# A change to a kernel

A Trainium2 kernel in raw Bass. Each change is traced through the code before it is run; then its result is given, and at the end why.

## The inputs

From the reference program:

~~~python
kernel_name = 'mk_gnn_preln_d4_gnn_r8_5c6352'
~~~

The reference program's inputs, by name, type and shape:

~~~text
x: float32 [3750, 256]
src: int32 [63750]
dst: int32 [63750]
edge_attr_64: float32 [63750, 64]
edge_type_8: int32 [63750]
L0_gnn_conv_weights: float32 [8, 4, 256, 64]
L0_gnn_attn_l: float32 [8, 4, 64]
L0_gnn_attn_r: float32 [8, 4, 64]
L0_gnn_h_bias: float32 [256]
L1_gnn_W: float32 [256, 10]
L1_gnn_bias: float32 [10]
L1_gnn_cluster_emb: float32 [10, 256]
L2_gnn_eps: float32 []
L2_gnn_ee_w1: float32 [64, 256]
L2_gnn_ee_b1: float32 [256]
L2_gnn_ee_w2: float32 [256, 256]
L2_gnn_ee_b2: float32 [256]
L2_gnn_w1: float32 [256, 1024]
L2_gnn_b1: float32 [1024]
L2_gnn_g1: float32 [1024]
L2_gnn_be1: float32 [1024]
L2_gnn_w2: float32 [1024, 1024]
L2_gnn_b2: float32 [1024]
L2_gnn_g2: float32 [1024]
L2_gnn_be2: float32 [1024]
L2_gnn_w3: float32 [1024, 256]
L2_gnn_b3: float32 [256]
L2_gnn_bn_g: float32 [256]
L2_gnn_bn_b: float32 [256]
L3_gnn_gamma: float32 [256]
L3_gnn_beta: float32 [256]
L3_gnn_W_l: float32 [256, 256]
L3_gnn_b_l: float32 [256]
L3_gnn_W_r: float32 [256, 256]
~~~

## The kernel

This version passes the check below. Parts that the changes do not touch are left out, as marked.

~~~python
from contextlib import ExitStack
import concourse.bass as bass
from concourse import mybir
P = 128
F32 = mybir.dt.float32
BF16 = mybir.dt.bfloat16
I32 = mybir.dt.int32
ALU = mybir.AluOpType
ACT = mybir.ActivationFunctionType
AX = mybir.AxisListType.X
DVE = mybir.EngineType.DVE
PE = mybir.EngineType.PE
BIG = 1e30
LN_EPS = 1e-5
class Steps:
    def __init__(self, eng, sem):
        self.eng, self.sem, self.n, self.u, self.per = eng, sem, 0, None, 0
    def __call__(self, ins):
        self.n += 1
        ins.then_inc(self.sem, 1)
        self.eng.wait_ge(self.sem, self.n if self.u is None else self.u * self.per + self.n)
    def enter(self, u, per):
        self.u, self.per, self.first = u, per, self.n
    def leave(self, trips):
        assert self.n - self.first == self.per, (self.n - self.first, self.per)
        self.n, self.u = self.first + trips * self.per, None
def gnn(nc, x, src, dst, edge_attr, edge_type, conv_w, attn_l, attn_r, h_bias, gcn_w, gcn_b, cluster,
        eps, ee_w1, ee_b1, ee_w2, ee_b2, w1, b1, g1, be1, w2, b2, g2, be2, w3, b3, bn_g, bn_b,
        gamma, beta, w_l, b_l, w_r, out):
    N, D = x.shape
    E = src.shape[0]
    R, H, _, DH = conv_w.shape
    RH = R * H
    K = gcn_w.shape[1]
    HID = w1.shape[1]
    ED = edge_attr.shape[1]
    KH = HID // P
    NT = -(-N // P)
    NJ = NT // 2
    NTAIL = N - (NT - 1) * P
    NPAD = NT * P
    LB, LT = 4, 125
    T = LB * LT
    IT = T // 10
    IL = IT // 2
    EFULL = E // P
    ETAIL = E - EFULL * P
    AW = NPAD + 40
    assert D == 2 * P and R * D == 2048 and NT % 2 == 0 and AW >= N + P and T * P >= E and EFULL == T - 2
    PAD_DST = 8000.0
    feat_d = nc.dram_tensor("feat_d", (NPAD, R * D), F32).ap()
    el_d = nc.dram_tensor("el_d", (NPAD, RH), F32).ap()
    y_d = nc.dram_tensor("y_d", (NPAD, K), F32).ap()
    h2_d = nc.dram_tensor("h2_d", (NPAD, D), F32).ap()
    h3_d = nc.dram_tensor("h3_d", (NPAD, D), F32).ap()
    rel_d = nc.dram_tensor("rel_d", (T * P,), BF16).ap()
    with ExitStack() as ctx:
        def sb(name, shape, dt=F32):
            return ctx.enter_context(nc.sbuf_tensor(name, shape, dt))
        def sem(name):
            return ctx.enter_context(nc.semaphore(name))
        PS = ctx.enter_context(nc.psum_tensor("PS", [P, 8, 512], F32))
        X = sb("X", [P, NT, D])
        ACC = sb("ACC", [P, 3, AW])
        HS = sb("HS", [P, 2, AW])
        SL = sb("SL", [P, 10, D])
        OHB = sb("OHB", [P, 1280])
        AL = sb("AL", [P, 2048])
        BG = sb("BG", [P, 15872])
        DREL = sb("DREL", [P, T + 5])
        IDXST = sb("IDXST", [P, T], I32)
        IDXS = sb("IDXS", [P, T], I32)
        BASE = sb("BASE", [1, T], I32)
        IX = sb("IX", [P, 2, 10], I32)
        IDENT = sb("IDENT", [P, P])
        IOTA = sb("IOTA", [P, P])
        IOTP = sb("IOTP", [P, 2])
        EPSC = sb("EPSC", [P, 1])
        W1A = sb("W1A", [ED + 1, D])
        EW2 = sb("EW2", [P, 2, D])
        GW = sb("GW", [P, 2, K])
        CE = sb("CE", [K, D])
        CW = sb("CW", [P, K])
        GB = sb("GB", [P, K])
        STAT = sb("STAT", [P, 2, 12])
        XST = sb("XST", [P, NT, 6])
        MV = sb("MV", [P, NT, 2])
        RS = sb("RS", [P, NT])
        NB = sb("NB", [P, NT])
        DG = sb("DG", [P, NT])
        COL = sb("COL", [P, 16])
        COL8 = sb("COL8", [P, 4, KH])
        SM = sb("SM", [P, 2, 8])
        YM = sb("YM", [P, 2, 8])
        REP = sb("REP", [LT, 2, LB, H])
        QEC = sb("QEC", [LT, 2, LB, H])
        QC = sb("QC", [LT, 4, LB])
        QI = sb("QI", [LT, 2, LB], I32)
        ALS = sb("ALS", [P, 2, 20])
        ONES = sb("ONES", [P, P])
        B2C, B1C, CSUM, CB2, SC2 = COL[:, 0:2], COL[:, 2:4], COL[:, 4:6], COL[:, 6:8], COL[:, 8:9]
        ACF = ACC[:, :, :].rearrange("p a n -> p (a n)")
        HSF = HS[:, :, :].rearrange("p a n -> p (a n)")
        SLF = SL[:, :, :].rearrange("p a n -> p (a n)")
        WALL = ACF[:, 0:4096].rearrange("p (c n) -> p c n", c=2)
        STAGE = ACF[:, 4096:8192].rearrange("p (i n) -> p i n", i=2)
        ATT = STAGE
        MF, MB, MFN, MBN = (ACF[0:LT, 8192 + 512 * i:8704 + 512 * i] for i in range(4))
        TF, STF = (ACF[0:LT, 10240 + 512 * i:10752 + 512 * i] for i in range(2))
        RELQ = ACF[0:LT, 11264:11520].bitcast(BF16)
        DI, SI, TI = (SLF[0:LT, 512 * i:512 * i + 512].bitcast(I32) for i in range(3))
        DF, SF = (SLF[0:LT, 1536 + 512 * i:2048 + 512 * i] for i in range(2))
        RELF = SLF[0:LT, 0:512]
        TM = HSF[:, 0:T * R].rearrange("p (t r) -> p t r", r=R)
        OHT = HSF[:, 4000:5280].bitcast(BF16).rearrange("p (h q e) -> p h q e", h=2, q=2)
        ELS = HSF[:, 6560:6560 + NT * RH].rearrange("p (t r) -> p t r", r=RH)
        EF, EB, EX = (HSF[0:LT, 2048 * i:2048 * i + 2048].rearrange("p (h n) -> p h n", h=H) for i in range(3))
        HT = BG[:, 0:2 * NPAD].rearrange("p (c n) -> p c n", c=2)
        SA = BG[:, 2 * NPAD:15872]
        ELA = SA[:, 0:T * H]
        FS, BS = (SA[0:LT, 5120 * i:5120 * i + 2048].rearrange("p (h n) -> p h n", h=H) for i in range(2))
        RB = SA[:, 6144:6784].bitcast(BF16).rearrange("p (h e) -> p h e", h=2)
        QR = SA[0:1, 6784:6784 + T].bitcast(I32)
        TMP = OHB[:, 0:10 * RH].rearrange("p (h n) -> p h n", h=2)
        ER = SA[:, 2048:2048 + NT * RH]
        ERB = ACF[:, 0:(NT + 1) * 3 * RH // 2].bitcast(BF16)
        AW_ = SA[:, 3072:3200].rearrange("p (c n) -> p c n", c=2)
        QE = QEC[:, :, :, :]
        ROWS = [HT[0:H, 0, 512 * i:512 * i + T + 1] for i in range(7)] + \
               [HT[0:H, 1, 512 * i:512 * i + T + 1] for i in range(7)]
        CF, CBK = ROWS[11:13]
        AR = OHB[:, 0:768].rearrange("p (i n) -> p i n", i=2)
        HR = OHB[:, 768:1280].rearrange("p (i n) -> p i n", i=2)
        HTR = BG[:, 15360:15872].rearrange("p (i c n) -> p i c n", i=2, c=2)
        HB = AL[:, 0:D]
        CSR = AL[:, D:2 * D].rearrange("p (c n) -> p c n", c=2)
        OH = OHB[:, :].rearrange("p (k n) -> p k n", k=10)
        EA = AL[:, 0:320].rearrange("p (k n) -> p k n", k=5)
        EAT = AL[0:ED + 1, 320:960].rearrange("p (k n) -> p k n", k=5)
        Y = AL[:, 960:960 + NT * K].rearrange("p (t k) -> p t k", k=K)
        HM = [BG[:, 15104:15616], AL[:, 1260:1772], BG[:, 15616:15872]]
        Z = AL[:, 1260:1260 + NT * K].rearrange("p (t k) -> p t k", k=K)
        ZM = AL[:, 1560:1560 + NT]
        SR = AL[:, 1590:1610].rearrange("p (i k) -> p i k", i=2)
        STR = AL[0:K, 1610:1866].rearrange("p (i n) -> p i n", i=2)
        W1S = BG[:, 0:2048].rearrange("p (c n) -> p c n", c=2)
        W2S = BG[:, 2048:10240].rearrange("p (c n) -> p c n", c=KH)
        W3S = BG[:, 10240:12288].rearrange("p (c n) -> p c n", c=KH)
        BR = [BG[:, 13312:14336], BG[:, 12288:13312]]
        SLOTS = [SL, BG[:, 10240:12800].rearrange("p (k n) -> p k n", k=10)]
        ELSL = SLF[:, 0:20 * H].rearrange("p (b k h) -> p b k h", b=2, k=10)
        B3R, GNR, BNR = (BG[:, 14336 + D * i:14336 + D * (i + 1)] for i in range(3))
        ZR = AL[:, :].rearrange("p (i n) -> p i n", i=2)
        H1T = SLF[:, 0:2048].rearrange("p (i c n) -> p i c n", i=2, c=KH)
        HIN = OHB[:, 0:512].rearrange("p (i c n) -> p i c n", i=2, c=2)
        H2R = OHB[:, 512:1024].rearrange("p (i n) -> p i n", i=2)
        WRAW = HSF[:, 0:1024].rearrange("p (w o n) -> p w o n", w=2, o=2)
        WLR = HSF[:, 1024:2048].rearrange("p (w c n) -> p w c n", w=2, c=2)
        HALL = BG[:, 0:NT * D].rearrange("p (t n) -> p t n", n=D)
        HR3 = AL[:, 0:2 * D].rearrange("p (i n) -> p i n", i=2)
        GMR, BTR, BLR = (HSF[:, 2048 + D * i:2048 + D * (i + 1)] for i in range(3))
        S = {}
        def s(name):
            if name not in S:
                S[name] = sem(name)
            return S[name]
        EDGE_ORDER = [[("sum", 0)], [("sum", 1), ("hidden", 0)], [("sum", 2)], [("sum", 3), ("hidden", 1)], [],
                      [("sum", 4), ("hidden", 2)], [("turn", 0)], [], [], []]
        gath = [sem(f"gathered{k}") for k in range(4)]
        def gathered(eng, g, w, b, h):
            eng.wait_ge(gath[2 * b + h], 5 * 16 * (IL * g + w + 1))
        def oh_count(g, u, h):
            return (2 * IT + 1) * (g - 1) + 2 * u + h + 1
        def mine(eng, ins, name, value):
            ins.then_inc(s(name), 1)
            eng.wait_ge(s(name), value)
        def pairs(eng, step=None, per=0):
            assert NJ % 3 == 0
            first = step.n if step else 0
            with eng.Fori(0, NJ // 3) as w:
                for b in range(3):
                    if step:
                        step.enter(3 * w + b, per)
                    yield 3 * w + b
                    if step:
                        assert step.n - first == per
                        step.n = first
            if step:
                step.n, step.u = first + NJ * per, None
        def rows_out(k, n):
            return 16 * (NJ * k + n + 1)
        def bc(ap, shape):
            return ap.broadcast_to(shape)
        def rows(d, t):
            return d[bass.ds(t * P, P), :]
        block = ctx.enter_context(nc.Block())
        @block.sync
        def _(sp):
            def load(dst_ap, src_ap, name):
                sp.dma_start(dst_ap, src_ap).then_inc(s(name), 16)
            def row(ap, n):
                return ap.partition_broadcast(n)
# ... lines 203 to 255 left out
            def edge_rows(par, u, last):
                sp.wait_ge(s("ea_used"), IT * par + u + 1)
                load(EA[:, 0:4, :], ea_even[:, bass.ds(5 * u, 4), par, :], "ea_in")
                if not last:
                    load(EA[:, 4:5, :], ea_even[:, bass.ds(5 * u + 4, 1), par, :], "ea_in")
                elif par == 0:
                    load(EA[0:ETAIL, 4, :], edge_attr[EFULL * P:E, :], "ea_in")
                else:
                    load(EA[:, 4, :], ea_even[:, 5 * u + 3, par, :], "ea_in")
            sp.wait_ge(s("f0_done"), NT + 2)
            with sp.Fori(0, IT - 1) as u:
                edge_rows(0, u, False)
            edge_rows(0, IT - 1, True)
            for j in pairs(sp):
                for i in range(2):
                    sp.wait_ge(s("n2_hr"), 2 * j + i + 1)
                    load(rows(h2_d, 2 * j + i), HR[:, i, :], f"rows_out{i}")
            with sp.Fori(0, IT - 1) as u:
                edge_rows(1, u, False)
            edge_rows(1, IT - 1, True)
# ... lines 276 to 282 left out
            for i in range(2):
                sp.wait_ge(s(f"m_y{i}"), NJ)
            for w, a in ((0, w_l), (1, w_r)):
                load(WRAW[:, w, :, :], a.rearrange("(o p) n -> p o n", p=P), "l3_in")
# ... lines 287 to 298 left out
            sp.wait_ge(s("o_ready"), NT)
            load(out[(NT - 1) * P:N, :], HR[0:NTAIL, 1, :], "rows_out1")
            for i in range(2):
                sp.wait_ge(s(f"rows_out{i}"), rows_out(2, NJ))
            sp.wait_ge(s("el_out"), 16)
            sp.wait_ge(s("y_out"), 16)
        @block.gpsimd
        def _(pool):
# ... lines 307 to 310 left out
            pool.iota(IOTA[:, :], pattern=[[1, P]], base=0, channel_multiplier=0,
                      allow_small_or_imprecise_dtypes=True).then_inc(s("const_ready"), 1)
            pool.iota(IOTP[:, :], pattern=[[P, 2]], base=0, channel_multiplier=1,
                      allow_small_or_imprecise_dtypes=True).then_inc(s("const_ready"), 1)
            def gather(g, table, width, idx):
                with pool.Fori(0, IL) as w:
                    step.enter(w, 2)
                    for b in range(2):
                        u = 2 * w + b
                        if g == 0:
                            pool.wait_ge(s("el_slots"), u + 1)
                        else:
                            pool.wait_ge(s("agg_ps"), T * (g - 1) + 10 * u + 10)
                        step(pool.tensor_copy(IX[:, b, :], idx[:, bass.ds(10 * u, 10)]))
                        pool.nop(nofuse=True)
                        for k in range(10):
                            pool.indirect_dma_start(
                                ELSL[:, b, k, :] if g == 0 else SLOTS[b][:, k, 0:width], None, table,
                                bass.IndirectOffsetOnAxis(ap=IX[:, b, k:k + 1], axis=0),
                            ).then_inc(gath[2 * b + k // 5], 16)
                    step.leave(IL)
            pool.wait_ge(s("idx_ready"), 2)
            pool.wait_ge(s("el_out"), 16)
            gather(0, el_d.rearrange("n (r h) -> (n r) h", r=R), H, IDXST)
            pool.wait_ge(s("el_slots"), IT + 2)
            pool.wait_ge(s("e_all"), 1)
            pool.memset(ACF[:, 0:8192], 0.0).then_inc(s("acc_zero"), 1)
            for i in range(2):
                pool.wait_ge(s(f"rows_out{i}"), rows_out(0, NJ))
            gather(1, feat_d.rearrange("n (r d) -> (n r) d", r=R), D, IDXST)
            pool.wait_ge(s("y_out"), 16)
            gather(2, y_d, K, IDXS)
            for i in range(2):
                pool.wait_ge(s(f"rows_out{i}"), rows_out(1, NJ))
            gather(3, h2_d, D, IDXS)
            for i in range(2):
                pool.wait_ge(s(f"m_y{i}"), NJ)
                pool.wait_ge(s(f"m_hin{i}"), NJ)
            pool.memset(ACC[:, 0:2, :], 0.0).then_inc(s("acc_zero"), 1)
            pool.wait_ge(s("h3_out"), 16 * (NT // 5))
            gather(4, h3_d, D, IDXS)
        @block.scalar
        def _(act):
            step = Steps(act, s("act_steps"))
            def rstd(l):
                act.wait_ge(s("norm_stats"), l + 1)
                act.activation(RS[:, :], MV[:, :, 1], ACT.Sqrt, bias=EPSC[:, 0:1]).then_inc(s("norm_sqrt"), 1)
                act.wait_ge(s("norm_scale"), l + 1)
            def norm_rows(l, used):
                rstd(l)
                for j in pairs(act):
                    for i in range(2):
                        t = 2 * j + i
                        for name, k, c in used:
                            act.wait_ge(s(name.format(i=i)), k(j, t))
                        act.activation(HR[:, i, :], X[:, bass.ds(t, 1), :], ACT.Relu, scale=RS[:, bass.ds(t, 1)],
                                       bias=NB[:, bass.ds(t, 1)]).then_inc(s(f"n{l}_hr"), 1)
            def norm_ring(l):
                rstd(l)
                for t in range(NT):
                    if t >= 10:
                        act.wait_ge(s(("n0_tp", "n1_used")[l]), t - 9)
                    act.activation(SL[:, t % 10, :], X[:, t, :], ACT.Relu, scale=RS[:, t:t + 1],
                                   bias=NB[:, t:t + 1]).then_inc(s(f"n{l}_hr"), 1)
            norm_ring(0)
            act.wait_ge(s("small_in"), 16 * 15)
            act.activation(B1C, B1C, ACT.Relu).then_inc(s("b1_relu"), 1)
            act.sem_inc(s("el_slots"), 2)
            with act.Fori(0, IL) as w:
                for b in range(2):
                    for h in range(2):
                        gathered(act, 0, w, b, h)
                    act.activation(ELA[:, bass.ds(10 * (2 * w + b) * H, 10 * H)].rearrange("p (k h) -> p k h", h=H),
                                   ELSL[:, b, :, :], ACT.Copy).then_inc(s("el_slots"), 1)
            act.wait_ge(s("e_ps"), 1)
            step(act.activation(EF, PS[0:LT, 0:H, 0:LB * P], ACT.Copy))
            act.activation(EB, PS[0:LT, 0:H, 0:LB * P], ACT.Copy).then_inc(s("e_sb"), 1)
            act.wait_ge(s("e_shift"), 1)
            act.activation(EX, EX, ACT.Exp).then_inc(s("e_exp"), 1)
            act.wait_ge(s("e_exp"), 1)
            act.activation(EF, EX, ACT.Copy).then_inc(s("x_sb"), 1)
            act.activation(EB, EX, ACT.Copy).then_inc(s("x_sb"), 1)
            act.wait_ge(s("alpha_ps"), 1)
            step(act.activation(AL[:, 0:T * H].rearrange("p (b t h) -> p b h t", b=LB, h=H),
                                PS[:, 0:LB, 0:LT * H].rearrange("p b (h t) -> p b h t", h=H), ACT.Copy))
            with act.Fori(0, IL) as w:
# ... lines 397 to 408 left out
                step.leave(IL)
            def take_columns(name, used, planes, parts):
                for j in pairs(act):
                    for i in range(2):
                        t = 2 * j + i
                        act.wait_ge(s(used), t + 1)
                        act.activation(AR[0:parts, i, 0:planes * P].rearrange("p (a n) -> p a n", a=planes),
                                       ACC[0:parts, 0:planes, bass.ds(t * P, P)], ACT.Copy).then_inc(s(name), 1)
            act.wait_ge(s("added"), T + 10)
            take_columns("f0_ar", "f0_tp", 3, P)
            act.wait_ge(s("f0_done"), NT + 2)
            act.activation(DG[:, :], DG[:, :], ACT.Sqrt, bias=1.0).then_inc(s("dg_sqrt"), 1)
            norm_ring(1)
            def edge_hidden(par):
                with act.Fori(0, IT) as u:
                    n = IT * par + u
                    act.wait_ge(s("ea_used"), n + 2)
                    act.activation(EAT[0:ED, 0:4, :], PS[0:ED, 2, :].rearrange("p (k n) -> p k n", k=4), ACT.Copy)
                    act.activation(EAT[0:ED, 4, :], PS[0:ED, 3, 0:P], ACT.Copy).then_inc(s("ea_t"), 1)
                    for q in range(3):
                        act.wait_ge(s("hid_ps"), 3 * n + q + 1)
                        act.activation(HM[q], PS[:, 4 + q, 0:512 if q < 2 else D], ACT.Relu).then_inc(s("hid_ready"), 1)
            edge_hidden(0)
            act.wait_ge(s("added"), 2 * T + 10)
            take_columns("f1_ar", "f1_tp", 1, K)
            act.wait_ge(s("z_shift"), 1)
            act.activation(Z, Z, ACT.Exp).then_inc(s("z_exp"), 1)
            act.wait_ge(s("z_soft"), 1)
            for j in pairs(act):
                for i in range(2):
                    t = 2 * j + i
                    act.wait_ge(s("g1_tp"), t + 1)
                    act.activation(SR[:, i, :], Z[:, bass.ds(t, 1), :], ACT.Copy).then_inc(s("g1_sr"), 1)
                for i in range(2):
                    t = 2 * j + i
                    act.wait_ge(s("g1_tp"), t + 3)
                    act.wait_ge(s("g1_mm"), t + 1)
                    act.activation(STR[:, i, :], PS[0:K, 2 + i, 0:P], ACT.Copy).then_inc(s("g1_st"), 1)
            norm_rows(2, [("n2_tp", lambda j, t: t + 1, 0), ("rows_out{i}", lambda j, t: rows_out(1, j), 0)])
            edge_hidden(1)
            def hidden_norm(i, j, l):
                n = 2 * j + l + 1
                act.wait_ge(s(f"m_var{i}"), n)
                act.activation(SM[:, i, 2:3], SM[:, i, 1:2], ACT.Sqrt, bias=EPSC[:, 0:1]).then_inc(s(f"m_sqrt{i}"), 1)
                act.wait_ge(s(f"m_scale{i}"), n)
                act.activation(ZR[:, i, :], ZR[:, i, :], ACT.Identity, scale=SM[:, i, 3:4],
                               bias=SM[:, i, 4:5]).then_inc(s(f"m_z{i}"), 1)
            def hidden_relu(i, j, l):
                act.wait_ge(s(f"m_t{i}"), 2 * j + l + 1)
                for c in range(KH):
                    last = act.activation(H1T[:, i, c, :], PS[:, 4 + 2 * i + c // 4, (c % 4) * P:(c % 4 + 1) * P],
                                          ACT.Relu, scale=COL8[:, 2 * l, c:c + 1], bias=COL8[:, 2 * l + 1, c:c + 1])
                last.then_inc(s(f"m_h{i}"), 1)
            def dense_pair(j, more):
# ... lines 463 to 471 left out
                for i in range(2):
                    act.wait_ge(s(f"y_var{i}"), j + 1)
                    act.activation(YM[:, i, 2:3], YM[:, i, 1:2], ACT.Sqrt, bias=EPSC[:, 0:1]).then_inc(s(f"y_sqrt{i}"), 1)
            hidden_norm(0, 0, 0)
            with act.Fori(0, NJ - 1) as j:
# ... lines 477 to 489 left out
            with act.Fori(0, NJ) as j:
                for i in range(2):
                    t = 2 * j + i
                    act.wait_ge(s("n3_tp"), t + 1)
                    act.activation(HR3[:, i, :], HALL[:, bass.ds(t, 1), :], ACT.Copy).then_inc(s("n3_hr"), 1)
        @block.tensor
        def _(pe):
            def turn(out_ap, in_ap, k):
                return pe.transpose(out_ap, in_ap, IDENT[0:k, 0:k])
            pe.sem_inc(s("agg_ps"), 20)
# ... lines 500 to 508 left out
            pe.wait_ge(s("prep_used"), 1)
            def norm_turn(l, t, i):
                pe.wait_ge(s(f"n{l}_hr"), t + 1)
                turn(PS[:, i, 0:P], HR[:, i, 0:P], P)
                turn(PS[:, i, P:D], HR[:, i, P:D], P).then_inc(s(f"n{l}_tp"), 1)
            def turn_ring(l, t):
                pe.wait_ge(s(f"n{l}_hr"), t + 1)
                if t >= 4:
                    pe.wait_ge(s(f"n{l}_ht"), t - 3)
                turn(PS[:, t % 4, 0:P], SL[:, t % 10, 0:P], P)
                turn(PS[:, t % 4, P:D], SL[:, t % 10, P:D], P).then_inc(s(f"n{l}_tp"), 1)
            pe.wait_ge(s("aw_ready"), 1)
            for t in range(NT + 2):
                if t < NT:
# ... lines 523 to 607 left out
                def net_turn(v, sums):
                    pe.wait_ge(s("ea_in"), 32 * (v + 1))
                    pe.wait_ge(s("hs_added"), sums + 1)
                    pe.nop(nofuse=True)
                    for kk in range(5):
                        last = turn(PS[0:ED, 2 + kk // 4, (kk % 4) * P:(kk % 4 + 1) * P], EA[:, kk, :], P)
                    last.then_inc(s("ea_used"), 1)
                def hidden(v, q):
                    pe.wait_ge(s("ea_t"), v + 1)
                    for kk in range(2 * q, min(2 * q + 2, 5)):
                        last = pe.matmul(PS[:, 4 + q, (kk % 2) * D:(kk % 2 + 1) * D], EAT[:, kk, :], W1A[:, :],
                                         start=True, stop=True)
                    last.then_inc(s("hid_ps"), 1)
                def hidden_sum(u, v, kk, more):
                    m = 5 * v + kk
                    pe.wait_ge(s("hid_ready"), 3 * v + kk // 2 + 1)
                    pe.wait_ge(s("oh_ready"), oh_count(g, u, (2 * kk + par) // 5))
                    if kk == 1 and more:
                        pe.wait_ge(s("ea_t"), v + 2)
                    pe.wait_ge(s("hs_added"), m + (1 if kk == 0 else 0))
                    for c in range(2):
                        o = (kk % 2) * D + c * P
                        last = pe.matmul(PS[:, 7 - 4 * (kk % 2), c * P:(c + 1) * P], HM[kk // 2][:, o:o + P],
                                         OH[:, 2 * kk + par, :], start=True, stop=True)
                    last.then_inc(s("hs_ps"), 1)
# ... lines 633 to 688 left out
            for j in pairs(pe):
                for i in range(2):
                    t = 2 * j + i
                    pe.wait_ge(s("f1_ar"), t + 1)
                    pe.wait_ge(s("f1_done"), t + 1)
                    pe.nop(nofuse=True)
                    turn(PS[:, i, 0:K], AR[0:K, i, 0:P], K).then_inc(s("f1_tp"), 1)
            pe.sem_inc(s("g1_tp"), 2)
            pe.sem_inc(s("g1_mm"), 2)
            for j in pairs(pe):
                for i in range(2):
                    t = 2 * j + i
                    pe.wait_ge(s("g1_sr"), t + 1)
                    pe.nop(nofuse=True)
                    turn(PS[0:K, 2 + i, 0:P], SR[:, i, :], P).then_inc(s("g1_tp"), 1)
                for i in range(2):
                    t = 2 * j + i
                    pe.wait_ge(s("g1_st"), t + 1)
                    pe.wait_ge(s("g1_done"), t + 1)
                    pe.matmul(PS[:, 4 + i, 0:D], STR[:, i, :], CE[:, :], start=True, stop=True)\
                        .then_inc(s("g1_mm"), 1)
            pe.sem_inc(s("n2_tp"), 2)
            for j in pairs(pe):
                for i in range(2):
                    pe.wait_ge(s("n2_done"), 2 * j + i + 1)
                    norm_turn(2, 2 * j + i, i)
            edge_sums(3, 2, par=1)
            pe.wait_ge(s("mlp_in"), 16 * 6)
            pe.wait_ge(s("added"), 3 * T + 10)
            pe.wait_ge(s("hs_added"), T + 1)
            def edge_part(i, j):
                for f in range(2):
                    for c in range(2):
                        last = pe.matmul(PS[:, 2 * i, f * P:(f + 1) * P], EW2[:, c, f * P:(f + 1) * P],
                                         HS[:, c, bass.ds((2 * j + i) * P, P)], start=(c == 0), stop=(c == 1))
                last.then_inc(s(f"m_ee{i}"), 1)
            def dense(i, lhs, w, banks, width, to):
                kc = w.shape[1]
                for q in banks:
                    for c in range(kc):
                        last = pe.matmul(PS[:, to + q, 0:width], lhs[:, i, c, :], w[:, c, q * width:(q + 1) * width],
                                         start=(c == 0), stop=(c == kc - 1))
                return last
            def dense1(i, j):
                pe.wait_ge(s(f"m_hin{i}"), j + 1)
                dense(i, HIN, W1S, range(2), 512, 2 * i).then_inc(s(f"m_ps{i}"), 1)
            def dense2(i, j, q):
                pe.wait_ge(s(f"m_h{i}"), 2 * j + 1)
                last = dense(i, H1T, W2S, [q], 512, 2 * i)
                if q == 1:
                    last.then_inc(s(f"m_ps{i}"), 1)
            def dense3(i, j):
                pe.wait_ge(s(f"m_h{i}"), 2 * j + 2)
                dense(i, H1T, W3S, [0], D, 4 + 2 * i).then_inc(s(f"m_y{i}"), 1)
            def turn_hidden(i, j, l):
                pe.wait_ge(s(f"m_z{i}"), 2 * j + l + 1)
                if l == 0:
                    pe.wait_ge(s(f"m_out{i}"), j + 1)
                for c in range(KH):
                    last = turn(PS[:, 4 + 2 * i + c // 4, (c % 4) * P:(c % 4 + 1) * P], ZR[:, i, c * P:(c + 1) * P], P)
                last.then_inc(s(f"m_t{i}"), 1)
# ... lines 750 to 783 left out
            def self_turn(j):
                for i in range(2):
                    pe.wait_ge(s("n3_hr"), 2 * j + i + 1)
                    pe.nop(nofuse=True)
                    turn(PS[:, 2 + i, 0:P], HR3[:, i, 0:P], P)
                    turn(PS[:, 2 + i, P:D], HR3[:, i, P:D], P).then_inc(s("n3_tp"), 1)
            def self_product(j):
                for i in range(2):
                    pe.wait_ge(s("n3_ht"), 2 * j + i + 1)
                    pe.wait_ge(s("n3_done"), 2 * j + i + 1)
                    for c in range(2):
                        last = pe.matmul(PS[:, 4 + i, 0:D], HTR[:, i, c, :], WLR[:, 1, c, :],
                                         start=(c == 0), stop=(c == 1))
                    last.then_inc(s("n3_ps"), 1)
# ... lines 798 to 809 left out
        def _(dve):
# ... lines 811 to 848 left out
            def row_stats(of=X, ready=None):
                for t in range(NT):
                    if ready:
                        dve.wait_ge(s(ready), t + 1)
                    last = dve.bn_stats(XST[:, t, :], of[:, t, :])
                step(last)
                for t in range(NT):
                    last = dve.bn_aggr(MV[:, t, :], XST[:, t, :])
                step(last)
            def norm_scale(l):
                dve.engine_nop().then_inc(s("norm_stats"), 1)
                dve.wait_ge(s("norm_sqrt"), l + 1)
                step(dve.reciprocal(RS[:, :], RS[:, :]))
                stt(out=NB[:, :], in0=MV[:, :, 0], scalar=-1.0, in1=RS[:, :], op0=ALU.mult, op1=ALU.mult)\
                    .then_inc(s("norm_scale"), 1)
# ... lines 864 to 876 left out
            def take_turned(l, t):
                dve.wait_ge(s(f"n{l}_tp"), t + 1)
                cp(HT[:, :, t * P:(t + 1) * P], PS[:, t % 4, 0:D].rearrange("p (c n) -> p c n", c=2))\
                    .then_inc(s(f"n{l}_ht"), 1)
# ... lines 881 to 913 left out
            def dst_one_hot(u, h):
                dve.wait_ge(s(f"rb_in{h}"), 16 * (u + 1))
                step(ts(OHT[:, h, 0, :], RB[:, h, :], IOTP[:, 0:1], None, ALU.is_equal))
                mine(dve, ts(OHT[:, h, 1, :], RB[:, h, :], IOTP[:, 1:2], None, ALU.is_equal), "oht_ready", 2 * u + h + 3)
# ... lines 918 to 943 left out
            DFR, DLR, J, W, KF, KB, KFN, KBN, JN, SFR, SBR = ROWS[0:11]
# ... lines 945 to 959 left out
                def scans():
                    for h in range(H):
                        step(dve.tensor_tensor_scan(FS[:, h, :], mf, EF[:, h, :], none, op0, op1))
                        step(dve.tensor_tensor_scan(BS[:, h, ::-1], mb[:, ::-1], EB[:, h, ::-1], none, op0, op1))
# ... lines 964 to 993 left out
            def edge_adds(g, parts, planes, par=None, beside=None):
                def one_hot(u, h):
                    k = slice(5 * (h % 2), 5 * (h % 2) + 5)
                    mine(dve, tt(OH[:, k, :], bc(IOTA[:, :].unsqueeze(1), [P, 5, P]),
                                 bc(DREL[:, bass.ds(10 * u + 5 * h, 5)].unsqueeze(2), [P, 5, P]), ALU.is_equal),
                         "oh_ready", oh_count(g, u, h))
                def step_pair(w, beside=()):
                    for b in range(2):
                        u = 2 * w + b
                        one_hot(u, 1)
                        _, base = nc.values_load_multi_w_load_instructions(
                            BASE[:, bass.ds(10 * u, 10)], engines=[DVE], min_val=0, max_val=N,
                            skip_runtime_bounds_check_because="clamped to N when it was computed")
                        for k in range(10):
                            n = T * (g - 1) + 10 * u + k
                            dve.wait_ge(s("agg_ps"), n + 21)
                            dve.wait_ge(s("added"), n + 10)
                            a = ACC[0:parts, 0:planes, bass.ds(base[k], P)]
                            tt(a, a, PS[0:parts, k % 2, 0:planes * P].rearrange("p (a n) -> p a n", a=planes),
                               ALU.add).then_inc(s("added"), 1)
                            if (b, k) in beside:
                                beside[b, k](w)
                            for what, kk in EDGE_ORDER[k] if par is not None else []:
                                if what == "sum":
                                    m = 5 * (IT * par + u) + kk
                                    dve.wait_ge(s("hs_ps"), m + 1)
                                    dve.wait_ge(s("hs_added"), m + 1)
                                    a = HS[:, :, bass.ds(base[2 * kk + par], P)]
                                    hv = PS[:, 7 - 4 * (kk % 2), 0:D].rearrange("p (a n) -> p a n", a=2)
                                    tt(a, a, hv, ALU.add).then_inc(s("hs_added"), 1)
                            if k == 6:
                                one_hot(u, 2)
                one_hot(0, 0)
                if beside:
                    with dve.Fori(0, NJ) as w:
                        step_pair(w, beside)
                with dve.Fori(NJ if beside else 0, IL) as w:
                    step_pair(w)
                dve.wait_ge(s("added"), T * g + 10)
# ... lines 1033 to 1052 left out
            step(tt(Y, PS[:, 4, 0:NT * K].rearrange("p (t k) -> p t k", k=K), bc(CW[:, :].unsqueeze(1), [P, NT, K]),
                    ALU.add))
            tt(Y, Y, bc(DG[:, :].unsqueeze(2), [P, NT, K]), ALU.mult).then_inc(s("y_ready"), 1)
            dve.wait_ge(s("y_ready"), 1)
            step(dve.memset(ACC[0:K, 0, :], 0.0))
# ... lines 1058 to 1076 left out
            step(dve.tensor_reduce(ZM, Z, AX, ALU.add))
            step(dve.reciprocal(ZM, ZM))
            tt(Z, Z, bc(ZM.unsqueeze(2), [P, NT, K]), ALU.mult).then_inc(s("z_soft"), 1)
            dve.sem_inc(s("g1_done"), 2)
            for j in pairs(dve):
                for i in range(2):
                    t = 2 * j + i
                    dve.wait_ge(s("g1_mm"), t + 3)
                    xt = X[:, bass.ds(t, 1), :].rearrange("p a d -> p (a d)")
                    mine(dve, tt(xt, xt, PS[:, 4 + i, 0:D], ALU.add), "g1_done", t + 3)
            row_stats()
            norm_scale(2)
            dve.sem_inc(s("n2_done"), 2)
            for j in pairs(dve, step, 6):
                for i in range(2):
                    t = 2 * j + i
                    dve.wait_ge(s("n2_tp"), t + 3)
                    a = [ACC[:, c, bass.ds(t * P, P)] for c in range(3)]
                    for c in range(2):
                        step(ts(a[c], PS[:, i, c * P:(c + 1) * P], SC2, CB2[:, c:c + 1], ALU.mult, ALU.add))
                    step(stt(out=a[0], in0=a[2], scalar=B2C[:, 0:1], in1=a[0], op0=ALU.mult, op1=ALU.add))
                    mine(dve, stt(out=a[1], in0=a[2], scalar=B2C[:, 1:2], in1=a[1], op0=ALU.mult, op1=ALU.add),
                         "n2_done", t + 3)
            step(dve.memset(ACC[:, 0:2, NPAD:AW], 0.0))
            for i in range(2):
                dve.wait_ge(s(f"rows_out{i}"), rows_out(1, NJ))
            edge_adds(3, P, 2, par=1)
            dve.wait_ge(s("mlp_in"), 16 * 6)
            dve.wait_ge(s("hs_added"), T + 1)
# ... lines 1106 to 1108 left out
            def scalars(m, i, name, n):
                dve.wait_ge(s(name), n)
                step(dve.reciprocal(m[:, i, 3:4], m[:, i, 2:3]))
                return stt(out=m[:, i, 4:5], in0=m[:, i, 0:1], scalar=-1.0, in1=m[:, i, 3:4],
                           op0=ALU.mult, op1=ALU.mult)
            def dense_in(i, j):
                dve.wait_ge(s(f"m_ee{i}"), j + 1)
                mine(dve, tt(HIN[:, i, :, :], ACC[:, 0:2, bass.ds((2 * j + i) * P, P)],
                             PS[:, 2 * i, 0:D].rearrange("p (c n) -> p c n", c=2), ALU.add), f"m_hin{i}", j + 1)
            def hidden_stats(i, j, l):
                n = 2 * j + l + 1
                dve.wait_ge(s(f"m_ps{i}"), n)
                step(tt(ZR[:, i, :], PS[:, 2 * i:2 * i + 2, :].rearrange("p a n -> p (a n)"), BR[l], ALU.add))
                dve.nop(nofuse=True)
                dve.bn_stats(STAT[:, i, 0:6], ZR[:, i, 0:512])
                step(dve.bn_stats(STAT[:, i, 6:12], ZR[:, i, 512:1024]))
                dve.nop(nofuse=True)
                mine(dve, dve.bn_aggr(SM[:, i, 0:2], STAT[:, i, 0:12]), f"m_var{i}", n)
                mine(dve, scalars(SM, i, f"m_sqrt{i}", n), f"m_scale{i}", n)
# ... lines 1128 to 1143 left out
            def mean_factor(j):
                a = ACC[:, 2:3, bass.ds(2 * j * P, 2 * P)]
                step(ts(a, a, 1.0, None, ALU.max))
                dve.nop(nofuse=True)
                step(dve.reciprocal(a, a))
            def dense_pair(j, more):
                hidden_stats(1, j, 0)
                mean_factor(j)
                hidden_stats(0, j, 1)
                if more:
                    dense_in(0, j + 1)
                hidden_stats(1, j, 1)
                if more:
                    hidden_stats(0, j + 1, 0)
                    dense_in(1, j + 1)
                dense_out(0, j)
                dense_out(1, j)
# ... lines 1161 to 1184 left out
            def self_columns(j):
                for i in range(2):
                    t = 2 * j + i
                    dve.wait_ge(s("n3_tp"), t + 3)
                    mine(dve, cp(HTR[:, i, :, :], PS[:, 2 + i, 0:D].rearrange("p (c n) -> p c n", c=2)), "n3_ht", t + 1)
            def self_add(j):
                for i in range(2):
                    t = 2 * j + i
                    dve.wait_ge(s("n3_ps"), t + 1)
                    xt = X[:, bass.ds(t, 1), :].rearrange("p a d -> p (a d)")
                    mine(dve, tt(xt, xt, PS[:, 4 + i, 0:D], ALU.add), "n3_done", t + 3)
                    mine(dve, tt(xt, xt, BLR, ALU.add), "n3_x", t + 1)
            edge_adds(4, P, 2, beside={(0, 5): self_columns, (1, 2): self_add})
            dve.sem_inc(s("o_free"), 2)
            for j in pairs(dve):
# ... lines 1200 to 1204 left out
                for i in range(2):
                    t = 2 * j + i
                    dve.wait_ge(s("o_ps"), t + 3)
                    dve.wait_ge(s(f"rows_out{i}"), rows_out(2, j))
                    dve_out = tt(HR[:, i, :], X[:, bass.ds(t, 1), :].rearrange("p a d -> p (a d)"), PS[:, i, 0:D], ALU.add)
                    mine(dve, dve_out, "o_ready", t + 1)
                    dve.sem_inc(s("o_free"), 1)
_INS = ['x', 'src', 'dst', 'edge_attr_64', 'edge_type_8', 'L0_gnn_conv_weights', 'L0_gnn_attn_l', 'L0_gnn_attn_r',
# ... lines 1213 to 1216 left out
_OUTS = [((3750, 256), 'float32')]
def kernel(**inputs):
# ... lines 1219 to 1224 left out
    for name in _INS:
        a = _np.ascontiguousarray(inputs[name]).reshape(_np.shape(inputs[name]) or (1,))
        arrays[f"in_{name}_dram"] = a
        args.append(nc.dram_tensor(f"in_{name}_dram", a.shape, _mybir.dt.from_np(a.dtype), kind="ExternalInput").ap())
    for i, (shape, dtype) in enumerate(_OUTS):
        dt = _mybir.dt.from_np(_np.dtype(dtype))
        args.append(nc.dram_tensor(f"out_{i}_dram", shape, dt, kind="ExternalOutput").ap())
# ... lines 1232 to 1236 left out
~~~

## The check

Each version is built for the chip and then run in the instruction-level simulator with its race detector on. The run must end, and the outputs must be finite and agree with the reference within bounds. A version can fail by a data race, a semaphore race, a deadlock, NaN or inf, wrong values, a read of memory that it has not written, or a refusal by the build. The simulator fills memory that was never written with NaN and refuses most reads of bytes that still belong to an earlier tile.

## Change 1, to the kernel above

~~~diff
--- before.py
+++ after.py
@@ -141,13 +141,12 @@
         HM = [BG[:, 15104:15616], AL[:, 1260:1772], BG[:, 15616:15872]]
         Z = AL[:, 1260:1260 + NT * K].rearrange("p (t k) -> p t k", k=K)
         ZM = AL[:, 1560:1560 + NT]
-        SR = AL[:, 1590:1610].rearrange("p (i k) -> p i k", i=2)
-        STR = AL[0:K, 1610:1866].rearrange("p (i n) -> p i n", i=2)
         W1S = BG[:, 0:2048].rearrange("p (c n) -> p c n", c=2)
         W2S = BG[:, 2048:10240].rearrange("p (c n) -> p c n", c=KH)
         W3S = BG[:, 10240:12288].rearrange("p (c n) -> p c n", c=KH)
         BR = [BG[:, 13312:14336], BG[:, 12288:13312]]
         SLOTS = [SL, BG[:, 10240:12800].rearrange("p (k n) -> p k n", k=10)]
+        STRS = [SLF[0:K, 0:20 * P], BG[0:K, 10240:10240 + 10 * P]]
         ELSL = SLF[:, 0:20 * H].rearrange("p (b k h) -> p b k h", b=2, k=10)
         B3R, GNR, BNR = (BG[:, 14336 + D * i:14336 + D * (i + 1)] for i in range(3))
         ZR = AL[:, :].rearrange("p (i n) -> p i n", i=2)
@@ -187,6 +186,11 @@
                         step.n = first
             if step:
                 step.n, step.u = first + NJ * per, None
+        def ring_size(l):
+            return 20 if l == 2 else 10
+        def ring(l, t):
+            k = t % ring_size(l)
+            return SLOTS[k // 10][:, k % 10, :]
         def rows_out(k, n):
             return 16 * (NJ * k + n + 1)
         def bc(ap, shape):
@@ -266,10 +270,11 @@
             with sp.Fori(0, IT - 1) as u:
                 edge_rows(0, u, False)
             edge_rows(0, IT - 1, True)
-            for j in pairs(sp):
-                for i in range(2):
-                    sp.wait_ge(s("n2_hr"), 2 * j + i + 1)
-                    load(rows(h2_d, 2 * j + i), HR[:, i, :], f"rows_out{i}")
+            for q in range(NT // 5):
+                sp.wait_ge(s("n2_hr"), 5 * q + 5)
+                k = 5 * q % 10
+                load(h2_d[5 * q * P:5 * (q + 1) * P, :].rearrange("(t p) d -> p t d", p=P),
+                     SLOTS[q // 2 % 2][:, k:k + 5, :], f"h2_out{min(q, 2)}")
             with sp.Fori(0, IT - 1) as u:
                 edge_rows(1, u, False)
             edge_rows(1, IT - 1, True)
@@ -299,7 +304,7 @@
             sp.wait_ge(s("o_ready"), NT)
             load(out[(NT - 1) * P:N, :], HR[0:NTAIL, 1, :], "rows_out1")
             for i in range(2):
-                sp.wait_ge(s(f"rows_out{i}"), rows_out(2, NJ))
+                sp.wait_ge(s(f"rows_out{i}"), rows_out(1, NJ))
             sp.wait_ge(s("el_out"), 16)
             sp.wait_ge(s("y_out"), 16)
         @block.gpsimd
@@ -340,8 +345,10 @@
             gather(1, feat_d.rearrange("n (r d) -> (n r) d", r=R), D, IDXST)
             pool.wait_ge(s("y_out"), 16)
             gather(2, y_d, K, IDXS)
-            for i in range(2):
-                pool.wait_ge(s(f"rows_out{i}"), rows_out(1, NJ))
+            pool.wait_ge(s("h2_out0"), 16)
+            pool.wait_ge(s("h2_out1"), 16)
+            pool.wait_ge(s("h2_out2"), 16 * (NT // 5 - 2))
+            pool.wait_ge(s("n2_tp"), NT)
             gather(3, h2_d, D, IDXS)
             for i in range(2):
                 pool.wait_ge(s(f"m_y{i}"), NJ)
@@ -356,21 +363,15 @@
                 act.wait_ge(s("norm_stats"), l + 1)
                 act.activation(RS[:, :], MV[:, :, 1], ACT.Sqrt, bias=EPSC[:, 0:1]).then_inc(s("norm_sqrt"), 1)
                 act.wait_ge(s("norm_scale"), l + 1)
-            def norm_rows(l, used):
-                rstd(l)
-                for j in pairs(act):
-                    for i in range(2):
-                        t = 2 * j + i
-                        for name, k, c in used:
-                            act.wait_ge(s(name.format(i=i)), k(j, t))
-                        act.activation(HR[:, i, :], X[:, bass.ds(t, 1), :], ACT.Relu, scale=RS[:, bass.ds(t, 1)],
-                                       bias=NB[:, bass.ds(t, 1)]).then_inc(s(f"n{l}_hr"), 1)
             def norm_ring(l):
                 rstd(l)
+                n = ring_size(l)
                 for t in range(NT):
-                    if t >= 10:
-                        act.wait_ge(s(("n0_tp", "n1_used")[l]), t - 9)
-                    act.activation(SL[:, t % 10, :], X[:, t, :], ACT.Relu, scale=RS[:, t:t + 1],
+                    if t >= n:
+                        act.wait_ge(s(("n0_tp", "n1_used", "n2_tp")[l]), t - n + 1)
+                    if l == 2 and t >= n and t % 5 == 0:
+                        act.wait_ge(s(f"h2_out{(t - n) // 5}"), 16)
+                    act.activation(ring(l, t), X[:, t, :], ACT.Relu, scale=RS[:, t:t + 1],
                                    bias=NB[:, t:t + 1]).then_inc(s(f"n{l}_hr"), 1)
             norm_ring(0)
             act.wait_ge(s("small_in"), 16 * 15)
@@ -434,17 +435,12 @@
             act.wait_ge(s("z_shift"), 1)
             act.activation(Z, Z, ACT.Exp).then_inc(s("z_exp"), 1)
             act.wait_ge(s("z_soft"), 1)
-            for j in pairs(act):
-                for i in range(2):
-                    t = 2 * j + i
-                    act.wait_ge(s("g1_tp"), t + 1)
-                    act.activation(SR[:, i, :], Z[:, bass.ds(t, 1), :], ACT.Copy).then_inc(s("g1_sr"), 1)
-                for i in range(2):
-                    t = 2 * j + i
-                    act.wait_ge(s("g1_tp"), t + 3)
-                    act.wait_ge(s("g1_mm"), t + 1)
-                    act.activation(STR[:, i, :], PS[0:K, 2 + i, 0:P], ACT.Copy).then_inc(s("g1_st"), 1)
-            norm_rows(2, [("n2_tp", lambda j, t: t + 1, 0), ("rows_out{i}", lambda j, t: rows_out(1, j), 0)])
+            for q in range(-(-NT // 4)):
+                n = min(4, NT - 4 * q)
+                act.wait_ge(s("g1_tp"), q + 1)
+                act.activation(STRS[q // 5][:, (q % 5) * 4 * P:((q % 5) * 4 + n) * P], PS[0:K, q % 4, 0:n * P],
+                               ACT.Copy).then_inc(s("g1_st"), 1)
+            norm_ring(2)
             edge_hidden(1)
             def hidden_norm(i, j, l):
                 n = 2 * j + l + 1
@@ -515,8 +511,8 @@
                 pe.wait_ge(s(f"n{l}_hr"), t + 1)
                 if t >= 4:
                     pe.wait_ge(s(f"n{l}_ht"), t - 3)
-                turn(PS[:, t % 4, 0:P], SL[:, t % 10, 0:P], P)
-                turn(PS[:, t % 4, P:D], SL[:, t % 10, P:D], P).then_inc(s(f"n{l}_tp"), 1)
+                turn(PS[:, t % 4, 0:P], ring(l, t)[:, 0:P], P)
+                turn(PS[:, t % 4, P:D], ring(l, t)[:, P:D], P).then_inc(s(f"n{l}_tp"), 1)
             pe.wait_ge(s("aw_ready"), 1)
             for t in range(NT + 2):
                 if t < NT:
@@ -693,25 +689,25 @@
                     pe.wait_ge(s("f1_done"), t + 1)
                     pe.nop(nofuse=True)
                     turn(PS[:, i, 0:K], AR[0:K, i, 0:P], K).then_inc(s("f1_tp"), 1)
-            pe.sem_inc(s("g1_tp"), 2)
-            pe.sem_inc(s("g1_mm"), 2)
-            for j in pairs(pe):
-                for i in range(2):
-                    t = 2 * j + i
-                    pe.wait_ge(s("g1_sr"), t + 1)
-                    pe.nop(nofuse=True)
-                    turn(PS[0:K, 2 + i, 0:P], SR[:, i, :], P).then_inc(s("g1_tp"), 1)
-                for i in range(2):
-                    t = 2 * j + i
-                    pe.wait_ge(s("g1_st"), t + 1)
-                    pe.wait_ge(s("g1_done"), t + 1)
-                    pe.matmul(PS[:, 4 + i, 0:D], STR[:, i, :], CE[:, :], start=True, stop=True)\
-                        .then_inc(s("g1_mm"), 1)
-            pe.sem_inc(s("n2_tp"), 2)
-            for j in pairs(pe):
-                for i in range(2):
-                    pe.wait_ge(s("n2_done"), 2 * j + i + 1)
-                    norm_turn(2, 2 * j + i, i)
+            NQ = -(-NT // 4)
+            pe.wait_ge(s("z_soft"), 1)
+            for q in range(NQ + 1):
+                if q < NQ:
+                    if q >= 4:
+                        pe.wait_ge(s("g1_st"), q - 3)
+                    for t in range(4 * q, min(4 * q + 4, NT)):
+                        last = turn(PS[0:K, q % 4, (t % 4) * P:(t % 4 + 1) * P], Z[:, t, :], P)
+                    last.then_inc(s("g1_tp"), 1)
+                if q >= 1:
+                    pe.wait_ge(s("g1_st"), q)
+                    for t in range(4 * (q - 1), min(4 * q, NT)):
+                        if t >= 4:
+                            pe.wait_ge(s("g1_done"), t - 3)
+                        pe.matmul(PS[:, 4 + t % 4, 0:D], STRS[t // 20][:, (t % 20) * P:(t % 20 + 1) * P], CE[:, :],
+                                  start=True, stop=True).then_inc(s("g1_mm"), 1)
+            for t in range(NT):
+                turn_ring(2, t)
+            pe.wait_ge(s("n2_ht"), NT)
             edge_sums(3, 2, par=1)
             pe.wait_ge(s("mlp_in"), 16 * 6)
             pe.wait_ge(s("added"), 3 * T + 10)
@@ -852,6 +848,8 @@
                         dve.wait_ge(s(ready), t + 1)
                     last = dve.bn_stats(XST[:, t, :], of[:, t, :])
                 step(last)
+                row_means()
+            def row_means():
                 for t in range(NT):
                     last = dve.bn_aggr(MV[:, t, :], XST[:, t, :])
                 step(last)
@@ -1077,29 +1075,27 @@
             step(dve.tensor_reduce(ZM, Z, AX, ALU.add))
             step(dve.reciprocal(ZM, ZM))
             tt(Z, Z, bc(ZM.unsqueeze(2), [P, NT, K]), ALU.mult).then_inc(s("z_soft"), 1)
-            dve.sem_inc(s("g1_done"), 2)
-            for j in pairs(dve):
-                for i in range(2):
-                    t = 2 * j + i
-                    dve.wait_ge(s("g1_mm"), t + 3)
-                    xt = X[:, bass.ds(t, 1), :].rearrange("p a d -> p (a d)")
-                    mine(dve, tt(xt, xt, PS[:, 4 + i, 0:D], ALU.add), "g1_done", t + 3)
-            row_stats()
+            for t in range(NT + 1):
+                if t < NT:
+                    dve.wait_ge(s("g1_mm"), t + 1)
+                    tt(X[:, t, :], X[:, t, :], PS[:, 4 + t % 4, 0:D], ALU.add).then_inc(s("g1_done"), 1)
+                if t >= 1:
+                    dve.wait_ge(s("g1_done"), t)
+                    last = dve.bn_stats(XST[:, t - 1, :], X[:, t - 1, :])
+            step(last)
+            row_means()
             norm_scale(2)
-            dve.sem_inc(s("n2_done"), 2)
-            for j in pairs(dve, step, 6):
-                for i in range(2):
-                    t = 2 * j + i
-                    dve.wait_ge(s("n2_tp"), t + 3)
-                    a = [ACC[:, c, bass.ds(t * P, P)] for c in range(3)]
-                    for c in range(2):
-                        step(ts(a[c], PS[:, i, c * P:(c + 1) * P], SC2, CB2[:, c:c + 1], ALU.mult, ALU.add))
-                    step(stt(out=a[0], in0=a[2], scalar=B2C[:, 0:1], in1=a[0], op0=ALU.mult, op1=ALU.add))
-                    mine(dve, stt(out=a[1], in0=a[2], scalar=B2C[:, 1:2], in1=a[1], op0=ALU.mult, op1=ALU.add),
-                         "n2_done", t + 3)
+            for t in range(NT):
+                dve.wait_ge(s("n2_tp"), t + 1)
+                for c in range(2):
+                    last = ts(ACC[:, c, t * P:(t + 1) * P], PS[:, t % 4, c * P:(c + 1) * P], SC2, CB2[:, c:c + 1],
+                              ALU.mult, ALU.add)
+                last.then_inc(s("n2_ht"), 1)
+            dve.wait_ge(s("n2_ht"), NT)
+            for c in range(2):
+                step(stt(out=ACC[:, c, 0:NPAD], in0=ACC[:, 2, 0:NPAD], scalar=B2C[:, c:c + 1], in1=ACC[:, c, 0:NPAD],
+                         op0=ALU.mult, op1=ALU.add))
             step(dve.memset(ACC[:, 0:2, NPAD:AW], 0.0))
-            for i in range(2):
-                dve.wait_ge(s(f"rows_out{i}"), rows_out(1, NJ))
             edge_adds(3, P, 2, par=1)
             dve.wait_ge(s("mlp_in"), 16 * 6)
             dve.wait_ge(s("hs_added"), T + 1)
@@ -1205,7 +1201,7 @@
                 for i in range(2):
                     t = 2 * j + i
                     dve.wait_ge(s("o_ps"), t + 3)
-                    dve.wait_ge(s(f"rows_out{i}"), rows_out(2, j))
+                    dve.wait_ge(s(f"rows_out{i}"), rows_out(1, j))
                     dve_out = tt(HR[:, i, :], X[:, bass.ds(t, 1), :].rearrange("p a d -> p (a d)"), PS[:, i, 0:D], ALU.add)
                     mine(dve, dve_out, "o_ready", t + 1)
                     dve.sem_inc(s("o_free"), 1)
~~~

### Trace

**Step 1. The diff, in order.**
- Views: SR and STR (AL 1590:1866) go. STRS is new: SLF[0:K, 0:2560] and BG[0:K, 10240:11520].
- Helpers: `ring_size` gives 20 for l == 2, else 10; `ring(l, t)` picks a slot of SL or of BG 10240:12800.
- sp: h2_d is stored in 6 DMAs of five tiles from the slots, on h2_out0, 1 and 2. The final rows_out wait goes from k = 2 to k = 1.
- Pool: before `gather(3, ...)` it waits on h2_out0/1/2 and n2_tp.
- act: `norm_rows` goes, `norm_ring` takes l = 2, and the g1 copies become 8 batches into STRS.
- PE: `turn_ring` reads `ring`. g1 turns Z directly into banks 0-3, four tiles a bank, with products in banks 4-7. n2 uses `turn_ring(2, t)`, then waits on n2_ht.
- DVE: `row_means` is split off; the X adds are interleaved with bn_stats; the n2 columns are written per tile, then two wide stt; the rows_out wait before `edge_adds(3, ...)` goes; the last rows_out wait uses k = 1.

**Step 2. Sizes.** N = 3750 gives NT = 30, NJ = 15, NPAD = 3840. K is 10 by SR's old width of 20 for i = 2. NQ = 8, and the last batch has 30 - 28 = 2 tiles.

**Step 3. Do the STRS indices agree between act and PE?**
- act q = 0 writes STRS[0] 0:512 and q = 4 writes 2048:2560. q = 5 writes STRS[1] 0:512, and q = 7 writes 1024:1280 with n = 2.
- PE t = 19 reads STRS[0] 2432:2560, t = 20 reads STRS[1] 0:128, and t = 29 reads 1152:1280.
- Both views end exactly there (20*128 and 10*128). Stationary [10, 128] and moving CE [10, 256] both start at partition 0. Every column is written before it is read.

**Step 4. g1 on PE and act.** Z must be final: `pe.wait_ge(s("z_soft"), 1)` sits on the increment of the tt that scales Z.
- q = 0..3 fill banks 0-3. q = 4 waits g1_st >= 1, so act has emptied bank 0. q = 7 waits g1_st >= 4, bank 3.
- act's batch q waits g1_tp >= q + 1, and g1_tp now grows once per batch, with no initial 2.
- Products of batch q - 1 wait g1_st >= q. At q = 8 that is 8, which act reaches.
- Earlier readers of banks 0-7: act's `edge_hidden(0)` precedes the z_exp increment, and DVE's sums and f1 reads precede z_soft. All of them come before the first turn.

**Step 5. Product banks.** t = 0..3 go to banks 4-7. t = 4 waits g1_done >= 1, t = 29 waits 26, which is the add of tile 25 in bank 5. DVE waits g1_mm >= t + 1. The removed sem_inc(2) calls on g1_mm, g1_done and g1_tp leave with the offsets in every wait. The old g1_done wait of t = 0 followed z_soft on DVE, and z_soft itself now gives that order. No cycle: product 4 needs add 0, and add 0 needs product 0.

**Step 6. Statistics.** At t = 1 DVE issues add 1, waits g1_done >= 1 and runs bn_stats on tile 0. At t = 30 there is no add, g1_done >= 30 is waited for, and tile 29 is taken. `step(last)` follows, then the aggregates. The same-engine read after write, which the Trainium skill's VectorE page says needs a semaphore, has one. `row_stats` still makes both passes, because it calls `row_means()`.

**Step 7. Can norm_ring(2) overwrite STRS while PE still reads it?** Its first write follows `rstd(2)`, which needs norm_stats >= 3, after all 30 g1_done, hence after all 30 products. SL and BG slots from gather 2 were consumed before added reached 2T + 10. Both regions are free.

**Step 8. Ring and store, by hand.**
- t = 0..9 use SL 0-9, 10..19 use BG slots 0-9, 20..29 use SL again.
- Stores: q = 0 SL 0:5, q = 1 SL 5:10, q = 2 and 3 the BG slots, q = 4 (4//2%2 = 0) SL 0:5, q = 5 SL 5:10. They match the tiles.
- t = 20 waits n2_tp >= 1 and h2_out0 >= 16. t = 25 waits n2_tp >= 6 and h2_out1 >= 16. t = 29 waits n2_tp >= 10.
- Store q waits n2_hr >= 5q + 5; for q = 5 that is 30.
- Is h2_out2 open to an early pass? It takes q = 2..5, 64 in all, and its only wait is 16*(6-2) = 64. A partial mix of DMA increments cannot meet that, so the DMA page's warning about a shared semaphore does not bite.

**Step 9. n2 turns.** Bank t%4 is rewritten at t = 4 after n2_ht >= 1, and at t = 29 after 26. DVE reads at n2_tp >= t + 1, and its second ts carries the increment; VectorE is strict FIFO, so the first is finished too. After n2_ht >= 30 the two stt cover 0:3840 of planes 0 and 1, the same columns as 30 tiles; each step waits. Plane 2 is only read. Output and in1 coincide element for element. The memset covers NPAD:AW.

**Step 10. Entry to phase 3.** Agg reuses banks 0 and 1, and net_turn banks 2 and 3; `pe.wait_ge(s("n2_ht"), NT)` closes that. Banks 4-7 were emptied by the adds. The gather overwrites all slots: n2_tp >= 30 clears PE, 16 + 16 + 64 clears the stores, and the same waits give h2_d complete before it is read.

**Step 11. The removed DVE wait on rows_out.** It protected HR (OHB 768:1280) from OH. h2 no longer passes through HR, and the feature stores were awaited by Pool before gather 1. AR's reads end with f1_tp, before f1 is finished. Nothing is left unprotected.

**Step 12. rows_out counts.** `rows_out(0, NJ)` is 256, while 15 stores give 240, so 16 are added beforehand in an unprinted line. Without the h2 stores the output phase starts at 256 = rows_out(1, 0) and ends at 496 = rows_out(1, 15). Both printed waits were moved. The remaining output lines of sp are left out and not touched.

**Step 13. Other overlaps.** Weights into BG 10240:12800 are loaded by unprinted sp lines after `edge_rows(1, ...)`. That loop ends only within phase 3 on PE, which needs gather 3 and so h2_out2. HM[1] covers Z, and in `edge_hidden(1)` act writes it only after norm_ring(2). Semaphores: four new names (h2_out0-2, n2_ht), two gone (g1_sr, n2_done); the full total cannot be formed from the printed lines, and growth is 2.

**Step 14. Weighing.** No fault stands. The riskiest new access is the second round of the ring over SL slots that both a store and PE read; `act.wait_ge(s(f"h2_out{(t - n) // 5}"), 16)` together with the n2_tp wait closes it. The arithmetic is unchanged. The forecast is a pass.

Verdict before the run: it passes the check (chance of passing: 90 in 100).

### Result

The version passed the check.

## Why change 1 passed

A near version failed with a semaphore race:

~~~text
SemaphoreRace: Activation (I-1499) waits for semaphore $130 h2_out >= 16, which can be met by SP (I-262) (incremented it to 16) and also by SP (I-264) (incremented it to 32): on hardware the wait may pass after either.
~~~

From that version to this one:

~~~diff
--- before.py
+++ after.py
@@ -142,6 +142,4 @@
         Z = AL[:, 1260:1260 + NT * K].rearrange("p (t k) -> p t k", k=K)
         ZM = AL[:, 1560:1560 + NT]
-        SR = AL[:, 1590:1610].rearrange("p (i k) -> p i k", i=2)
-        STR = AL[0:K, 1610:1866].rearrange("p (i n) -> p i n", i=2)
         W1S = BG[:, 0:2048].rearrange("p (c n) -> p c n", c=2)
         W2S = BG[:, 2048:10240].rearrange("p (c n) -> p c n", c=KH)
@@ -277,5 +275,5 @@
                 k = 5 * q % 10
                 load(h2_d[5 * q * P:5 * (q + 1) * P, :].rearrange("(t p) d -> p t d", p=P),
-                     SLOTS[q // 2 % 2][:, k:k + 5, :], "h2_out")
+                     SLOTS[q // 2 % 2][:, k:k + 5, :], f"h2_out{min(q, 2)}")
             with sp.Fori(0, IT - 1) as u:
                 edge_rows(1, u, False)
@@ -348,5 +346,7 @@
             pool.wait_ge(s("y_out"), 16)
             gather(2, y_d, K, IDXS)
-            pool.wait_ge(s("h2_out"), 16 * (NT // 5))
+            pool.wait_ge(s("h2_out0"), 16)
+            pool.wait_ge(s("h2_out1"), 16)
+            pool.wait_ge(s("h2_out2"), 16 * (NT // 5 - 2))
             pool.wait_ge(s("n2_tp"), NT)
             gather(3, h2_d, D, IDXS)
@@ -371,5 +371,5 @@
                         act.wait_ge(s(("n0_tp", "n1_used", "n2_tp")[l]), t - n + 1)
                     if l == 2 and t >= n and t % 5 == 0:
-                        act.wait_ge(s("h2_out"), 16 * ((t - n) // 5 + 1))
+                        act.wait_ge(s(f"h2_out{(t - n) // 5}"), 16)
                     act.activation(ring(l, t), X[:, t, :], ACT.Relu, scale=RS[:, t:t + 1],
                                    bias=NB[:, t:t + 1]).then_inc(s(f"n{l}_hr"), 1)
@@ -708,4 +708,5 @@
             for t in range(NT):
                 turn_ring(2, t)
+            pe.wait_ge(s("n2_ht"), NT)
             edge_sums(3, 2, par=1)
             pe.wait_ge(s("mlp_in"), 16 * 6)
~~~

The second round of the ring is the tightest place. For t = 20 the ScalarE queue overwrites SL slot 0, which store q = 0 reads; for t = 25 it overwrites SL slot 5, the first that store q = 1 reads. `act.wait_ge(s(f"h2_out{(t - n) // 5}"), 16)` keeps this right, because h2_out0 and h2_out1 each receive exactly one store. h2_out2 collects q = 2 to 5, and its only wait is `16 * (NT // 5 - 2)` = 64, the full total.

The near version put all six stores on `"h2_out"` and waited for `16 * ((t - n) // 5 + 1)`, 16 at t = 20. Store 1 needs only n2_hr >= 10, so it can be in flight with store 0 by then. The message says that the wait for 16 can be met by I-262 and also by I-264; these are likely stores 0 and 1. The deciding rule is in the message. The Trainium skill's DMA page gives the mechanism: up to 16 engines finish independently, so two DMAs in flight on one semaphore can fill a count before the earlier one has landed. On a chip ScalarE could then overwrite rows that store 0 still reads (not run).

The trace in hindsight. The forecast was right. Step 8 decided it: one store on each of h2_out0 and h2_out1, and 4 stores giving 64 on h2_out2 with a single wait at 64. Recounted, t = 20 waits n2_tp >= 1, t = 25 waits 6, t = 29 waits 10; rows_out runs from 256 to 496. Step 12 rested on an unprinted earlier increment of 16, step 13 on unprinted weight loads and on an unformed semaphore total, and step 10 partly on `edge_sums`, whose body is partly left out. The pass settles these doubts for the simulator and the build only.

To carry over. When row stores move to ring slots that are reused, count for each wait that frees a slot how many DMAs can be in flight on its semaphore. A partial count over several stores is unsafe when the increment of a store that it does not count is ordered neither after the wait nor after the increments that it counts; one semaphore per store, or a single wait for the full total, holds.
